# A change to a kernel

A Trainium2 kernel in raw Bass. Each change is traced through the code before it is run; then its result is given, and at the end why.

## The inputs

From the reference program:

~~~python
kernel_name = 'mk_xattn_seq_d1_seqx_r2_d3dc25'
_drawn_inputs = setup_inputs
def setup_inputs(seed: int=0):
    np.random.seed(seed)
    _w = jnp.asarray
    def _rec_inputs():
        import jax
        import jax.numpy as jnp
        _rk = jax.random.key(seed)
        x = -0.0003929 + 0.9999 * jax.random.normal(jax.random.fold_in(_rk, 1), (8, 512, 1024), jnp.float32)
        _lenS = 512 - jax.random.randint(jax.random.fold_in(_rk, 7), (8,), 0, max(1, 512 // 4) + 1, jnp.int32)
        _lenS2 = 512 - jax.random.randint(jax.random.fold_in(_rk, 8), (8,), 0, max(1, 512 // 4) + 1, jnp.int32)
        _ctx_2048P = jax.random.normal(jax.random.fold_in(_rk, 11), (8, 16, 1024), jnp.float32)
        _ctx_2048c = jax.random.dirichlet(jax.random.fold_in(_rk, 511), 0.3 * jnp.ones((16,), jnp.float32), (8, 512))
        _ctx_2048t = jnp.einsum('bsk,bkd->bsd', _ctx_2048c, _ctx_2048P)
        _ctx_2048t = _ctx_2048t * jax.lax.rsqrt(jnp.mean(jnp.square(_ctx_2048t)) + 1e-12) * 0.953939
        ctx_2048 = 2.81802e-05 + 1.00001 * (_ctx_2048t + 0.3 * jax.random.normal(jax.random.fold_in(_rk, 611), (8, 512, 1024), jnp.float32))
        return (x, ctx_2048)
    x, ctx_2048 = _rec_inputs()
    def _L0_xattn_setup():
        import jax, jax.numpy as jnp
        import numpy as np
        B, C1, C2, N = (8, 512, 512, 1024)
        D = C2 // 8
        key = jax.random.key(seed)
        ks = jax.random.split(key, 8)
        s1 = 1.0 / np.sqrt(C1)
        s2 = 1.0 / np.sqrt(C2)
        return {'x1': jax.random.normal(ks[0], (B, C1, N), jnp.float32), 'x2': jax.random.normal(ks[1], (B, C2, N), jnp.float32), 'Wq': jax.random.uniform(ks[2], (D, C1), jnp.float32, -s1, s1), 'bq': jax.random.uniform(ks[3], (D,), jnp.float32, -s1, s1), 'Wk': jax.random.uniform(ks[4], (D, C2), jnp.float32, -s2, s2), 'bk': jax.random.uniform(ks[5], (D,), jnp.float32, -s2, s2), 'Wv': jax.random.uniform(ks[6], (C1, C2), jnp.float32, -s2, s2), 'bv': jax.random.uniform(ks[7], (C1,), jnp.float32, -s2, s2)}
    _L0_xattn_all = _L0_xattn_setup()
    _L0_xattn_in = {k: v for k, v in _L0_xattn_all.items() if k in ('Wq', 'bq', 'Wk', 'bk', 'Wv', 'bv')}
    del _L0_xattn_all
    return {'x': x, 'ctx_2048': ctx_2048, 'L0_xattn_Wq': _L0_xattn_in['Wq'], 'L0_xattn_bq': _L0_xattn_in['bq'], 'L0_xattn_Wk': _L0_xattn_in['Wk'], 'L0_xattn_bk': _L0_xattn_in['bk'], 'L0_xattn_Wv': _L0_xattn_in['Wv'], 'L0_xattn_bv': _L0_xattn_in['bv']}
def setup_inputs(seed=0):
    import zlib
    import numpy as np
    out = dict(_drawn_inputs(seed))
    spreads = {}
    factors = {'L0_xattn_bq': 2.746, 'L0_xattn_bk': 8.0}
    for name, (base, spread) in spreads.items():
        noise = np.random.default_rng([zlib.crc32(name.encode()), seed]).standard_normal(out[name].shape)
        drawn = base * np.exp(spread * noise) if base else spread * noise
        out[name] = jnp.asarray(drawn.astype(out[name].dtype))
    for name, factor in factors.items():
        out[name] = (out[name] * factor).astype(out[name].dtype)
    return out
~~~

## The kernel

This version passes the check below. Lines that stand in the diff are not repeated here, as marked.

~~~python
from contextlib import ExitStack
import concourse.bass as bass
from concourse import mybir
F32 = mybir.dt.float32
F32R = mybir.dt.float32r
ACT = mybir.ActivationFunctionType
ALU = mybir.AluOpType
AX_X = mybir.AxisListType.X
B, C, N, D = 8, 512, 1024, 64
P = 128
KT = C // P
CT = C // P
MT = N // P
HALVES = 2
NH = N // HALVES
NT = NH // P
# ... lines 17 to 25 stand in the diff
            return ctx.enter_context(nc.sbuf_tensor(name, shape, dt))
        def psum(name, shape):
# ... lines 28 to 40 stand in the diff
        k_hh = sb("k_hh", [P, N], F32R)
        k_ll = sb("k_ll", [P, N], F32R)
        cross = sb("cross", [D, N], F32)
        full = sb("full", [D, N], F32)
        o_sb = sb("o_sb", [P, OUTS, NH], F32)
        wv_hi = sb("wv_hi", [P, KT, C], F32R)
# ... lines 47 to 78 stand in the diff
        s_wqlo = sem("s_wqlo")
        s_wvhi = sem("s_wvhi")
        s_wvlo = sem("s_wvlo")
        s_x1hi = sem("s_x1hi")
        s_x1lo_e = sem("s_x1lo_e")
        s_x1lo_o = sem("s_x1lo_o")
        s_x2hi = sem("s_x2hi")
        s_x2lo = sem("s_x2lo")
        s_q = sem("s_q")
        s_k = sem("s_k")
        s_qcross = sem("s_qcross")
        s_kcross = sem("s_kcross")
        s_qsum = sem("s_qsum")
        s_ksum = sem("s_ksum")
        s_qhi = sem("s_qhi")
        s_qlo = sem("s_qlo")
        s_khi = sem("s_khi")
        s_klo = sem("s_klo")
        s_s = sem("s_s")
        s_max = sem("s_max")
# ... lines 99 to 194 stand in the diff
                act.wait_ge(s_k, b + 1)
                cross_rows(1).then_inc(s_kcross, 1)
            def k_high(b):
# ... lines 198 to 286 stand in the diff
        @block.vector
        def _(dve):
            def sub(out, a, hi):
                return nc.vector.tensor_tensor(out, a, hi.bitcast(F32), ALU.subtract)
            def join(bias, slot):
                return nc.vector.scalar_tensor_tensor(
                    out=full[:], in0=s_ps[0:D, slot, :, :].rearrange("p a n -> p (a n)"), scalar=bias[:, 0:1],
                    in1=cross[:], op0=ALU.add, op1=ALU.add)
            def q_sum(b):
                dve.wait_ge(s_qcross, b + 1)
                join(bias_q, 0).then_inc(s_qsum, 1)
            def q_low(b):
                dve.wait_ge(s_qhi, b + 1)
                sub(q_st[D:2 * D, :], full[:], q_st[0:D, :]).then_inc(s_qlo, 1)
            def k_sum(b):
                dve.wait_ge(s_kcross, b + 1)
                join(bias_k, 1).then_inc(s_ksum, 1)
            def k_low(b):
                for half in range(2):
                    dve.wait_ge(s_khi, b * 2 + half + 1)
# ... lines 307 to 313 stand in the diff
                                        AX_X, ALU.max, negate=True).then_inc(s_max, 1)
            def normalise(b, t):
# ... lines 316 to 364 stand in the diff
                if last:
                    out(b, 1, 2)
                    out(b, 1, 3)
# ... lines 368 to 473 stand in the diff
            def v_group(b, m):
                pe.wait_ge(s_acc, b * ACC + m + 1)
                for k in range(KT):
# ... lines 477 to 502 stand in the diff
                pe.wait_ge(s_x2lo, b * KT + KT)
# ... lines 504 to 567 stand in the diff
_INS = ["x", "ctx_2048", "L0_xattn_Wq", "L0_xattn_bq", "L0_xattn_Wk", "L0_xattn_bk", "L0_xattn_Wv", "L0_xattn_bv"]
def kernel(**inputs):
    import numpy as _np
    import concourse.bacc as _bacc
    from concourse import mybir as _mybir
    from concourse.bass_utils import run_bass_kernel_spmd as _run
    nc = _bacc.Bacc("TRN2", target_bir_lowering=False, num_devices=1)
    arrays, args = {}, []
    for name in _INS:
        a = _np.asarray(inputs[name])
        if a.ndim == 2:
            a = a.T
        if name == "L0_xattn_bv":
            a = a.reshape(CT, P).T.reshape(C)
        a = _np.ascontiguousarray(a)
        arrays[f"in_{name}_dram"] = a
        args.append(nc.dram_tensor(f"in_{name}_dram", a.shape, _mybir.dt.from_np(a.dtype), kind="ExternalInput").ap())
    out = nc.dram_tensor("out_dram", (B, C, N), F32, kind="ExternalOutput").ap()
    build(nc, *args, out)
    r = _run(nc, [arrays], core_ids=[0])
    return r.results[0]["out_dram"]
~~~

## The check

Each version is built for the chip and then run in the instruction-level simulator with its race detector on. The run must end, and the outputs must be finite and agree with the reference within bounds. A version can fail by a data race, a semaphore race, a deadlock, NaN or inf, wrong values, a read of memory that it has not written, or a refusal by the build. The simulator fills memory that was never written with NaN and refuses most reads of bytes that still belong to an earlier tile. The race detector takes semaphore waits and drains, with what follows from them, as order. Queue order serves between TensorE's matmuls and transposes, except in the row-tile case below; on another engine it does not order a compute instruction's write after an earlier compute instruction's read, whatever the distance. It also counts as data races, when nothing orders them, two engines on one PSUM bank and 32-partition quadrant, reads included; two matmuls from different row tiles of one tiling mode into one bank and quadrant; and two Pool instructions in which different Q7 cores both read or both write the same 16 partitions, the cores being counted from each operand's start partition. A wait on an engine's compute instruction covers its earlier compute instructions. Most reads of SBUF or PSUM bytes last written under another tensor's name are refused, padding included.

## Change 1, to the kernel above

~~~diff
--- before.py
+++ after.py
@@ -17,9 +17,12 @@
 ST = HALVES * NT
 OG = HALVES * CT
 ACC = MT + OG
-VT = MT // 2
+BANKS = 4
 OUTS = 4
-FREE = 2
+Q = 32
+NQ = P // Q
+PAIRS = MT // 2
+MOVED = NQ * NQ * 16
 def build(nc, x1_d, x2_d, wq_d, bq_d, wk_d, bk_d, wv_d, bv_d, out_d):
     with ExitStack() as ctx:
         def sb(name, shape, dt):
@@ -28,13 +31,14 @@
             return ctx.enter_context(nc.psum_tensor(name, shape, F32))
         def sem(name):
             return ctx.enter_context(nc.semaphore(name))
-        x1 = sb("x1", [P, 2 * KT * N], F32)
-        x2 = sb("x2", [P, 2, N], F32)
+        stage = sb("stage", [P, KT, N], F32)
         xs_hi = sb("xs_hi", [P, KT, N], F32R)
         xs_lo = sb("xs_lo", [P, KT, N], F32R)
         vt_hi = sb("vt_hi", [P, MT, C], F32R)
         vt_lo = sb("vt_lo", [P, MT, C], F32R)
-        probs = sb("probs", [P, NT, N], F32)
+        probs = sb("probs", [P, 2, N], F32)
+        blocks = sb("blocks", [P, N // Q, NT, Q], F32)
+        pt_raw = sb("pt_raw", [P, MT, NH], F32)
         pt_hi = sb("pt_hi", [P, MT, NH], F32R)
         pt_lo = sb("pt_lo", [P, MT, NH], F32R)
         q_st = sb("q_st", [P, N], F32R)
@@ -47,32 +51,30 @@
         wv_lo = sb("wv_lo", [P, KT, C], F32R)
         wq_s = sb("wq_s", [P, KT, P], F32R)
         wk_s = sb("wk_s", [P, KT, P], F32R)
-        ident = sb("ident", [P, P], F32)
         bias_q = sb("bias_q", [D, 1], F32)
         bias_k = sb("bias_k", [D, 1], F32)
         bias_v = sb("bias_v", [P, CT], F32)
         negmax = sb("negmax", [P, ST], F32)
         rowsum = sb("rowsum", [P, ST], F32)
         inv = sb("inv", [P, ST], F32)
-        wv_raw = probs[:, 0:2, :].rearrange("p a (k c) -> p (a k) c", c=C)
-        wq_raw = probs[:, 2, 0:KT * D].rearrange("p (k d) -> p k d", d=D)
-        wk_raw = probs[:, 2, KT * D:2 * KT * D].rearrange("p (k d) -> p k d", d=D)
+        wv_raw = pt_raw[:, 0:KT, :]
+        wq_raw = pt_raw[:, KT, 0:KT * D].rearrange("p (k d) -> p k d", d=D)
+        wk_raw = pt_raw[:, KT, KT * D:2 * KT * D].rearrange("p (k d) -> p k d", d=D)
+        x0_raw = blocks[:].rearrange("p (k a) t r -> p k (a t r)", k=KT)
         x0_hi = pt_hi[:].rearrange("p (k a) n -> p k (a n)", k=KT)
         x0_lo = pt_lo[:].rearrange("p (k a) n -> p k (a n)", k=KT)
-        acc_ps = psum("acc_ps", [P, 2, NH])
+        acc_ps = psum("acc_ps", [P, BANKS, NH])
         s_ps = psum("s_ps", [P, 2, 2, NH])
-        t_ps = psum("t_ps", [P, 2, NH])
         s_wk = sem("s_wk")
         s_wq = sem("s_wq")
         s_bk = sem("s_bk")
         s_bqv = sem("s_bqv")
         s_wv = [sem(f"s_wv_{k}") for k in range(KT)]
-        s_x20 = [sem(f"s_x20_{k}") for k in range(KT)]
-        s_x1 = [sem(f"s_x1_{k}") for k in range(KT)]
-        s_x2 = [sem(f"s_x2_{i}") for i in range(2)]
+        s_x0 = [sem(f"s_x0_{k}") for k in range(KT)]
+        s_in = [sem(f"s_in_{k}") for k in range(KT)]
+        s_res = [sem(f"s_res_{i}") for i in range(OUTS)]
         s_out = [sem(f"s_out_{i}") for i in range(OUTS)]
-        s_id0 = sem("s_id0")
-        s_id = sem("s_id")
+        s_moved = sem("s_moved")
         s_wkhi = sem("s_wkhi")
         s_wklo = sem("s_wklo")
         s_wqhi = sem("s_wqhi")
@@ -99,96 +101,120 @@
         s_exp = sem("s_exp")
         s_inv = sem("s_inv")
         s_norm = sem("s_norm")
-        s_t = sem("s_t")
-        s_thi = sem("s_thi")
-        s_tlo = sem("s_tlo")
+        s_blk = sem("s_blk")
+        s_phi = sem("s_phi")
+        s_plo = sem("s_plo")
+        s_used = sem("s_used")
         s_v = sem("s_v")
         s_vhi = sem("s_vhi")
         s_o = sem("s_o")
         s_acc = sem("s_acc")
         block = ctx.enter_context(nc.Block())
-        def x1_tile(b, k, lo=0, n=N):
-            at = (b % 2) * (KT * N) + (k * N + lo)
-            return x1[:, bass.ds(at, n)]
-        def x2_raw0(k):
-            return x1_tile(1, k)
+        def half_of(b, h):
+            return b * HALVES + h
         @block.sync
         def _(sp):
-            def load_x2(b, k):
-                sp.dma_start(x2[:, k % 2, :], x2_d[b, k * P:(k + 1) * P, :]).then_inc(s_x2[k % 2], 16)
+            def load(src, b, k):
+                sp.dma_start(stage[:, k, :], src[b, k * P:(k + 1) * P, :]).then_inc(s_in[k], 16)
+            def residual(b, h, c):
+                sp.dma_start(o_sb[:, c, :],
+                             x1_d[b, c * P:(c + 1) * P, h * NH:(h + 1) * NH]).then_inc(s_res[c], 16)
+            def next_residual(b, h, c):
+                sp.wait_ge(s_out[c], half_of(b, h) * 16)
+                residual(b, h, c)
             def store(b, h, c):
-                g = h * CT + c
-                sp.wait_ge(s_acc, b * ACC + FREE + MT + g + 1)
+                sp.wait_ge(s_acc, b * ACC + BANKS + MT + h * CT + c + 1)
                 sp.dma_start(out_d[b, c * P:(c + 1) * P, h * NH:(h + 1) * NH],
-                             o_sb[:, g % OUTS, :]).then_inc(s_out[g % OUTS], 16)
+                             o_sb[:, c, :]).then_inc(s_out[c], 16)
+            def move(b, h):
+                sp.wait_ge(s_blk, half_of(b, h) * NT + NT)
+                for i in range(NQ):
+                    src = blocks[i * Q:(i + 1) * Q, :, :, :].rearrange("p (m j) t r -> p j m (t r)", j=NQ)
+                    for j in range(NQ):
+                        sp.dma_start(pt_raw[j * Q:(j + 1) * Q, :, i * P:(i + 1) * P],
+                                     src[:, j, :, :]).then_inc(s_moved, 16)
             def batch(b, last):
-                if not last:
-                    nb = b + 1
-                    sp.wait_ge(s_acc, b * ACC + FREE)
-                    sp.wait_ge(s_x1hi, b * KT + KT)
-                    sp.wait_ge(s_x2lo, b * KT + KT)
+                nb = b + 1
+                if not last:
                     for k in range(KT):
-                        sp.dma_start(x1_tile(nb, k),
-                                     x1_d[nb, k * P:(k + 1) * P, :]).then_inc(s_x1[k], 16)
-                    for k in range(2):
-                        load_x2(nb, k)
-                for h in range(HALVES):
-                    for c in range(CT):
-                        store(b, h, c)
-                        if not last and h == 0 and c in (1, 2):
-                            sp.wait_ge(s_x2lo, b * KT + KT + c)
-                            load_x2(nb, 1 + c)
-            for k in range(KT):
-                rows = slice(k * P, (k + 1) * P)
-                sp.dma_start(x2_raw0(k), x2_d[0, rows, :]).then_inc(s_x20[k], 16)
+                        sp.wait_ge(s_x2lo, b * KT + k + 1)
+                        load(x1_d, nb, k)
+                store(b, 0, 0)
+                move(b, 1)
+                store(b, 0, 1)
+                next_residual(b, 1, 0)
+                if not last:
+                    for k in range(KT):
+                        if k % 2:
+                            sp.wait_ge(s_x1lo_o, b * 2 + 2 + k // 2 + 1)
+                        else:
+                            sp.wait_ge(s_x1lo_e, b * 2 + 2 + k // 2 + 1)
+                        load(x2_d, nb, k)
+                for c in (2, 3):
+                    store(b, 0, c)
+                    next_residual(b, 1, c - 1)
+                store(b, 1, 0)
+                next_residual(b, 1, 3)
+                for c in range(1, CT):
+                    store(b, 1, c)
+                    if not last:
+                        next_residual(nb, 0, c - 1)
+                if not last:
+                    move(nb, 0)
+                    next_residual(nb, 0, CT - 1)
+            for k in range(KT):
+                load(x2_d, 0, k)
                 if k == 0:
                     sp.dma_start(wk_raw, wk_d.rearrange("(k p) d -> p k d", p=P)).then_inc(s_wk, 16)
-                sp.dma_start(wv_raw[:, k, :], wv_d[rows, :]).then_inc(s_wv[k], 16)
-            sp.dma_start(bias_k[:], bk_d.rearrange("(d a) -> d a", a=1)).then_inc(s_bk, 16)
-            for k in range(KT):
-                sp.dma_start(x1_tile(0, k), x1_d[0, k * P:(k + 1) * P, :]).then_inc(s_x1[k], 16)
+                sp.dma_start(x0_raw[:, k, :], x1_d[0, k * P:(k + 1) * P, :]).then_inc(s_x0[k], 16)
                 if k == 0:
                     sp.dma_start(wq_raw, wq_d.rearrange("(k p) d -> p k d", p=P)).then_inc(s_wq, 16)
-                    sp.dma_start(bias_q[:], bq_d.rearrange("(d a) -> d a", a=1)).then_inc(s_bqv, 16)
-                    sp.dma_start(bias_v[:], bv_d.rearrange("(p c) -> p c", p=P)).then_inc(s_bqv, 16)
+            for k in range(KT):
+                sp.dma_start(wv_raw[:, k, :], wv_d[k * P:(k + 1) * P, :]).then_inc(s_wv[k], 16)
+            sp.dma_start(bias_k[:], bk_d.rearrange("(d a) -> d a", a=1)).then_inc(s_bk, 16)
+            sp.dma_start(bias_q[:], bq_d.rearrange("(d a) -> d a", a=1)).then_inc(s_bqv, 16)
+            sp.dma_start(bias_v[:], bv_d.rearrange("(p c) -> p c", p=P)).then_inc(s_bqv, 16)
+            for c in range(CT):
+                residual(0, 0, c)
+            sp.wait_ge(s_wqlo, 1)
+            sp.wait_ge(s_wklo, 1)
+            sp.wait_ge(s_wvlo, KT)
+            move(0, 0)
             with sp.Fori(0, B - 1) as b:
                 batch(b, False)
             batch(B - 1, True)
             for i in range(OUTS):
-                sp.wait_ge(s_out[i], 16 * (B * OG // OUTS + 1))
+                sp.wait_ge(s_out[i], 16 * B * HALVES)
         @block.gpsimd
         def _(pool):
             def low(out, src, hi):
                 return nc.gpsimd.tensor_tensor(out, src, hi.bitcast(F32), ALU.subtract)
-            nc.gpsimd.memset(ident[:], 0.0).then_inc(s_id0, 1)
-            pool.wait_ge(s_id0, 1)
-            nc.gpsimd.affine_select(out=ident[:], in_=ident[:], compare_op=ALU.not_equal, fill=1.0, base=0,
-                                    pattern=[[-1, P]], channel_multiplier=1).then_inc(s_id, 1)
             for k in (0, 2):
                 pool.wait_ge(s_x1hi, k + 1)
-                low(x0_lo[:, k, :], x1_tile(0, k), x0_hi[:, k, :]).then_inc(s_x1lo_e, 1)
+                low(x0_lo[:, k, :], x0_raw[:, k, :], x0_hi[:, k, :]).then_inc(s_x1lo_e, 1)
             with pool.Fori(0, B - 1) as b:
                 for k in (0, 2):
                     pool.wait_ge(s_x1hi, b * KT + KT + k + 1)
-                    low(xs_lo[:, k, :], x1_tile(b + 1, k), xs_hi[:, k, :]).then_inc(s_x1lo_e, 1)
+                    low(xs_lo[:, k, :], stage[:, k, :], xs_hi[:, k, :]).then_inc(s_x1lo_e, 1)
                 for k in range(KT):
                     pool.wait_ge(s_x2hi, b * KT + KT + k + 1)
-                    low(xs_lo[:, k, :], x2[:, k % 2, :], xs_hi[:, k, :]).then_inc(s_x2lo, 1)
+                    low(xs_lo[:, k, :], stage[:, k, :], xs_hi[:, k, :]).then_inc(s_x2lo, 1)
         @block.scalar
         def _(act):
             def copy(out, in_):
                 return nc.scalar.activation(out, in_, ACT.Copy)
             def round_x1(b, k):
-                act.wait_ge(s_x1[k], (b + 1) * 16)
-                copy(xs_hi[:, k, :], x1_tile(b, k)).then_inc(s_x1hi, 1)
+                act.wait_ge(s_in[k], b * 32)
+                copy(xs_hi[:, k, :], stage[:, k, :]).then_inc(s_x1hi, 1)
             def round_x2(b, k):
-                act.wait_ge(s_x2[k % 2], (b * 2 + k // 2 - 1) * 16)
-                copy(xs_hi[:, k, :], x2[:, k % 2, :]).then_inc(s_x2hi, 1)
+                act.wait_ge(s_in[k], b * 32 + 16)
+                copy(xs_hi[:, k, :], stage[:, k, :]).then_inc(s_x2hi, 1)
             def cross_rows(slot):
                 return copy(cross[:], s_ps[D:2 * D, slot, :, :].rearrange("p a n -> p (a n)"))
-            def q_post(b):
+            def q_cross(b):
                 act.wait_ge(s_q, b + 1)
                 cross_rows(0).then_inc(s_qcross, 1)
+            def q_high(b):
                 act.wait_ge(s_qsum, b + 1)
                 copy(q_st[0:D, :], full[:]).then_inc(s_qhi, 1)
             def k_cross(b):
@@ -198,89 +224,91 @@
                 act.wait_ge(s_ksum, b + 1)
                 for half in range(2):
                     copy(k_hh[half * D:(half + 1) * D, :], full[:]).then_inc(s_khi, 1)
-            def exp(b, t):
+            def exp(b, t, first=False):
                 act.wait_ge(s_max, b * ST + t + 1)
-                nc.scalar.activation(probs[:, t % NT, :], s_ps[:, t % 2, :, :].rearrange("p a n -> p (a n)"),
+                if not first:
+                    act.wait_ge(s_blk, b * ST + t - 1)
+                nc.scalar.activation(probs[:, t % 2, :], s_ps[:, t % 2, :, :].rearrange("p a n -> p (a n)"),
                                      ACT.Exp, bias=negmax[:, t:t + 1],
                                      accum_out=rowsum[:, t:t + 1]).then_inc(s_exp, 1)
             def v_hi(b, m):
                 act.wait_ge(s_v, b * MT + m + 1)
-                copy(vt_hi[:, m, :], acc_ps[:, m % 2, :]).then_inc(s_vhi, 1)
-            def t_hi(b, h, m):
-                act.wait_ge(s_t, b * 2 * MT + h * MT + m + 1)
-                copy(pt_hi[:, m, :], t_ps[:, m % 2, :]).then_inc(s_thi, 1)
+                copy(vt_hi[:, m, :], acc_ps[:, m % BANKS, :]).then_inc(s_vhi, 1)
+            def p_hi(b, h, j, first=False):
+                if j == 0:
+                    act.wait_ge(s_moved, half_of(b, h) * MOVED + MOVED)
+                if not first:
+                    if j < PAIRS - 1:
+                        act.wait_ge(s_used, half_of(b, h) * (PAIRS - 1) - (PAIRS - 1) + j + 1)
+                    else:
+                        act.wait_ge(s_o, half_of(b, h) * CT)
+                copy(pt_hi[:, 2 * j:2 * j + 2, :], pt_raw[:, 2 * j:2 * j + 2, :]).then_inc(s_phi, 1)
+            def v_phase_tail(b, first=False):
+                p_hi(b, 0, 0, first)
+                v_hi(b, 5)
+                p_hi(b, 0, 1, first)
+                exp(b, 4)
+                v_hi(b, 6)
+                p_hi(b, 0, 2, first)
+                v_hi(b, 7)
+                p_hi(b, 0, 3, first)
             def batch(b, last):
                 nb = b + 1
                 if not last:
                     round_x1(nb, 0)
-                for m in range(VT, MT):
-                    t_hi(b, 0, m)
-                exp(b, 4)
+                exp(b, 5)
                 if not last:
                     round_x1(nb, 1)
-                exp(b, 5)
-                if not last:
                     round_x1(nb, 2)
+                exp(b, 6)
+                if not last:
                     round_x1(nb, 3)
-                exp(b, 6)
                 exp(b, 7)
                 if not last:
-                    q_post(nb)
-                    round_x2(nb, 0)
-                    round_x2(nb, 1)
-                for m in range(MT):
-                    t_hi(b, 1, m)
-                    if not last and m == 3:
-                        round_x2(nb, 2)
-                    if not last and m == 6:
-                        round_x2(nb, 3)
+                    q_cross(nb)
+                    q_high(nb)
+                    for k in range(KT):
+                        round_x2(nb, k)
+                for j in range(PAIRS):
+                    p_hi(b, 1, j)
                 if last:
                     return
                 k_cross(nb)
                 k_high(nb)
                 for t in range(NT):
                     exp(nb, t)
-                for m in range(MT):
+                for m in range(5):
                     v_hi(nb, m)
-                    if m >= MT - VT:
-                        t_hi(nb, 0, m - (MT - VT))
-            for k in range(KT):
-                act.wait_ge(s_x20[k], 16)
-                copy(xs_hi[:, k, :], x2_raw0(k)).then_inc(s_x2hi, 1)
+                v_phase_tail(nb)
+            for k in range(KT):
+                act.wait_ge(s_in[k], 16)
+                copy(xs_hi[:, k, :], stage[:, k, :]).then_inc(s_x2hi, 1)
                 if k == 0:
                     act.wait_ge(s_wk, 16)
                     copy(wk_s[:, :, 0:D], wk_raw).then_inc(s_wkhi, 1)
+                act.wait_ge(s_x0[k], 16)
+                copy(x0_hi[:, k, :], x0_raw[:, k, :]).then_inc(s_x1hi, 1)
+                if k == 0:
+                    act.wait_ge(s_wq, 16)
+                    copy(wq_s[:, :, 0:D], wq_raw).then_inc(s_wqhi, 1)
+            for k in range(KT):
                 act.wait_ge(s_wv[k], 16)
                 copy(wv_hi[:, k, :], wv_raw[:, k, :]).then_inc(s_wvhi, 1)
-            def round_x0(k):
-                act.wait_ge(s_x1[k], 16)
-                copy(x0_hi[:, k, :], x1_tile(0, k)).then_inc(s_x1hi, 1)
-            act.wait_ge(s_wq, 16)
-            copy(wq_s[:, :, 0:D], wq_raw).then_inc(s_wqhi, 1)
-            round_x0(0)
-            k_cross(0)
+                if k == 1:
+                    k_cross(0)
+            k_high(0)
+            q_cross(0)
+            q_high(0)
             v_hi(0, 0)
-            round_x0(1)
             v_hi(0, 1)
-            round_x0(2)
-            k_high(0)
-            round_x0(3)
+            exp(0, 0, first=True)
+            exp(0, 1, first=True)
             v_hi(0, 2)
-            q_post(0)
+            exp(0, 2)
+            exp(0, 3)
             v_hi(0, 3)
             v_hi(0, 4)
-            act.wait_ge(s_wqlo, 1)
-            act.wait_ge(s_wklo, 1)
-            act.wait_ge(s_wvlo, KT)
-            exp(0, 0)
-            exp(0, 1)
-            v_hi(0, 5)
-            exp(0, 2)
-            exp(0, 3)
-            v_hi(0, 6)
-            v_hi(0, 7)
-            for m in range(VT):
-                t_hi(0, 0, m)
+            v_phase_tail(0, first=True)
             with act.Fori(0, B - 1) as b:
                 batch(b, False)
             batch(B - 1, True)
@@ -307,7 +335,7 @@
                     sub(k_ll[half * D:(half + 1) * D, :], full[:], k_hh[0:D, :]).then_inc(s_klo, 1)
             def low_x1(b, k):
                 dve.wait_ge(s_x1hi, b * KT + k + 1)
-                sub(xs_lo[:, k, :], x1_tile(b, k), xs_hi[:, k, :]).then_inc(s_x1lo_o, 1)
+                sub(xs_lo[:, k, :], stage[:, k, :], xs_hi[:, k, :]).then_inc(s_x1lo_o, 1)
             def neg_max(b, t):
                 dve.wait_ge(s_s, b * ST + t + 1)
                 nc.vector.tensor_reduce(negmax[:, t:t + 1], s_ps[:, t % 2, :, :].rearrange("p a n -> p (a n)"),
@@ -316,49 +344,68 @@
                 dve.wait_ge(s_exp, b * ST + t + 1)
                 nc.vector.reciprocal(inv[:, t:t + 1], rowsum[:, t:t + 1]).then_inc(s_inv, 1)
                 dve.wait_ge(s_inv, b * ST + t + 1)
-                nc.vector.tensor_scalar(probs[:, t % NT, :], probs[:, t % NT, :], inv[:, t:t + 1], None,
+                nc.vector.tensor_scalar(probs[:, t % 2, :], probs[:, t % 2, :], inv[:, t:t + 1], None,
                                         ALU.mult).then_inc(s_norm, 1)
+            def turn(b, t, first=False):
+                h, i = t // NT, t % NT
+                if i == 0 and not first:
+                    dve.wait_ge(s_moved, half_of(b, h) * MOVED)
+                dve.wait_ge(s_norm, b * ST + t + 1)
+                nc.vector.transpose(blocks[:, :, i, :],
+                                    probs[:, t % 2, :].rearrange("p (j r) -> p j r", r=Q)).then_inc(s_blk, 1)
             def v_lo(b, m):
                 dve.wait_ge(s_vhi, b * MT + m + 1)
-                sub(vt_lo[:, m, :], acc_ps[:, m % 2, :], vt_hi[:, m, :]).then_inc(s_acc, 1)
-            def t_lo(b, h, m):
-                dve.wait_ge(s_thi, b * 2 * MT + h * MT + m + 1)
-                sub(pt_lo[:, m, :], t_ps[:, m % 2, :], pt_hi[:, m, :]).then_inc(s_tlo, 1)
+                sub(vt_lo[:, m, :], acc_ps[:, m % BANKS, :], vt_hi[:, m, :]).then_inc(s_acc, 1)
+            def p_lo(b, h, j):
+                dve.wait_ge(s_phi, half_of(b, h) * PAIRS + j + 1)
+                sub(pt_lo[:, 2 * j:2 * j + 2, :], pt_raw[:, 2 * j:2 * j + 2, :],
+                    pt_hi[:, 2 * j:2 * j + 2, :]).then_inc(s_plo, 1)
             def out(b, h, c):
-                g = h * CT + c
-                dve.wait_ge(s_o, b * OG + g + 1)
-                dve.wait_ge(s_out[g % OUTS], (b * HALVES + h + 1) * 16)
+                dve.wait_ge(s_o, b * OG + h * CT + c + 1)
+                dve.wait_ge(s_res[c], half_of(b, h) * 16 + 16)
                 nc.vector.scalar_tensor_tensor(
-                    out=o_sb[:, g % OUTS, :], in0=acc_ps[:, g % 2, :], scalar=bias_v[:, c:c + 1],
-                    in1=x1_tile(b, c, h * NH, NH), op0=ALU.add, op1=ALU.add).then_inc(s_acc, 1)
+                    out=o_sb[:, c, :], in0=acc_ps[:, c % BANKS, :], scalar=bias_v[:, c:c + 1],
+                    in1=o_sb[:, c, :], op0=ALU.add, op1=ALU.add).then_inc(s_acc, 1)
+            def v_phase_tail(b):
+                p_lo(b, 0, 0)
+                v_lo(b, 5)
+                p_lo(b, 0, 1)
+                neg_max(b, 4)
+                v_lo(b, 6)
+                normalise(b, 4)
+                p_lo(b, 0, 2)
+                turn(b, 4)
+                v_lo(b, 7)
+                p_lo(b, 0, 3)
             def batch(b, last):
                 nb = b + 1
-                neg_max(b, 4)
-                for m in range(VT, MT):
-                    t_lo(b, 0, m)
                 neg_max(b, 5)
-                normalise(b, 4)
+                normalise(b, 5)
+                turn(b, 5)
+                neg_max(b, 6)
+                if not last:
+                    low_x1(nb, 1)
+                normalise(b, 6)
+                turn(b, 6)
                 out(b, 0, 0)
-                if not last:
-                    low_x1(nb, 1)
-                neg_max(b, 6)
-                normalise(b, 5)
+                neg_max(b, 7)
                 if not last:
                     low_x1(nb, 3)
-                neg_max(b, 7)
-                normalise(b, 6)
+                normalise(b, 7)
+                turn(b, 7)
                 out(b, 0, 1)
-                normalise(b, 7)
-                if not last:
+                if not last:
+                    dve.wait_ge(s_klo, nb * 2)
                     q_sum(nb)
                     q_low(nb)
                 out(b, 0, 2)
-                for m in range(MT - 1):
-                    t_lo(b, 1, m)
+                for j in range(PAIRS - 1):
+                    p_lo(b, 1, j)
                 out(b, 0, 3)
-                t_lo(b, 1, MT - 1)
+                p_lo(b, 1, PAIRS - 1)
                 out(b, 1, 0)
                 if not last:
+                    dve.wait_ge(s_qlo, nb + 1)
                     k_sum(nb)
                     k_low(nb)
                 out(b, 1, 1)
@@ -368,106 +415,99 @@
                     return
                 neg_max(nb, 0)
                 out(b, 1, 2)
+                normalise(nb, 0)
                 neg_max(nb, 1)
-                normalise(nb, 0)
+                turn(nb, 0)
+                normalise(nb, 1)
+                turn(nb, 1)
                 neg_max(nb, 2)
-                normalise(nb, 1)
+                normalise(nb, 2)
+                turn(nb, 2)
                 out(b, 1, 3)
                 neg_max(nb, 3)
-                normalise(nb, 2)
                 normalise(nb, 3)
-                for m in range(MT):
+                turn(nb, 3)
+                for m in range(5):
                     v_lo(nb, m)
-                    if m >= MT - VT:
-                        t_lo(nb, 0, m - (MT - VT))
-            for i in range(OUTS):
-                nc.vector.memset(o_sb[:, i, 0:1], 0.0).then_inc(s_out[i], 16)
-            nc.vector.memset(negmax[:], 0.0).then_inc(s_acc, FREE)
-            nc.vector.memset(rowsum[:], 0.0).then_inc(s_tlo, FREE)
+                v_phase_tail(nb)
+            nc.vector.memset(negmax[:], 0.0).then_inc(s_acc, BANKS)
             for k in range(KT):
                 dve.wait_ge(s_x2hi, k + 1)
-                sub(xs_lo[:, k, :], x2_raw0(k), xs_hi[:, k, :]).then_inc(s_x2lo, 1)
+                sub(xs_lo[:, k, :], stage[:, k, :], xs_hi[:, k, :]).then_inc(s_x2lo, 1)
                 if k == 0:
                     dve.wait_ge(s_wkhi, 1)
                     sub(wk_s[:, :, D:2 * D], wk_raw, wk_s[:, :, 0:D]).then_inc(s_wklo, 1)
+                    dve.wait_ge(s_wqhi, 1)
+                    sub(wq_s[:, :, D:2 * D], wq_raw, wq_s[:, :, 0:D]).then_inc(s_wqlo, 1)
+                if k % 2:
+                    dve.wait_ge(s_x1hi, k + 1)
+                    sub(x0_lo[:, k, :], x0_raw[:, k, :], x0_hi[:, k, :]).then_inc(s_x1lo_o, 1)
+            for k in range(KT):
                 dve.wait_ge(s_wvhi, k + 1)
                 sub(wv_lo[:, k, :], wv_raw[:, k, :], wv_hi[:, k, :]).then_inc(s_wvlo, 1)
-            def low_x0(k):
-                dve.wait_ge(s_x1hi, k + 1)
-                sub(x0_lo[:, k, :], x1_tile(0, k), x0_hi[:, k, :]).then_inc(s_x1lo_o, 1)
-            dve.wait_ge(s_wqhi, 1)
-            sub(wq_s[:, :, D:2 * D], wq_raw, wq_s[:, :, 0:D]).then_inc(s_wqlo, 1)
-            dve.wait_ge(s_bk, 16)
+                if k == 1:
+                    dve.wait_ge(s_bk, 16)
+                    k_sum(0)
+            k_low(0)
             dve.wait_ge(s_bqv, 2 * 16)
-            k_sum(0)
-            v_lo(0, 0)
-            low_x0(1)
-            v_lo(0, 1)
-            k_low(0)
-            low_x0(3)
-            v_lo(0, 2)
+            dve.wait_ge(s_klo, 2)
             q_sum(0)
             q_low(0)
-            v_lo(0, 3)
-            v_lo(0, 4)
+            v_lo(0, 0)
+            v_lo(0, 1)
             neg_max(0, 0)
             neg_max(0, 1)
             normalise(0, 0)
-            v_lo(0, 5)
+            dve.wait_ge(s_x1lo_e, 2)
+            turn(0, 0, first=True)
             normalise(0, 1)
+            turn(0, 1)
+            v_lo(0, 2)
             neg_max(0, 2)
             neg_max(0, 3)
             normalise(0, 2)
-            v_lo(0, 6)
+            turn(0, 2)
             normalise(0, 3)
-            v_lo(0, 7)
-            for m in range(VT):
-                t_lo(0, 0, m)
+            turn(0, 3)
+            v_lo(0, 3)
+            v_lo(0, 4)
+            v_phase_tail(0)
             with dve.Fori(0, B - 1) as b:
                 batch(b, False)
             batch(B - 1, True)
         @block.tensor
         def _(pe):
-            def project_tile(weights, hi, lo, slot, k):
+            def project_tile(weights, hi, lo, slot, k, by_rows=False):
                 for part, x in enumerate((hi, lo)):
                     for h in range(HALVES):
-                        mm = nc.tensor.matmul(s_ps[:, slot, h, :], weights[:, k, :],
-                                              x[:, k, h * NH:(h + 1) * NH],
+                        cols = x[:, k, h * NH:(h + 1) * NH]
+                        if by_rows:
+                            cols = cols.rearrange("p (i t r) -> p t i r", i=NQ, t=NT)
+                        mm = nc.tensor.matmul(s_ps[:, slot, h, :], weights[:, k, :], cols,
                                               start=(k == 0 and part == 0), stop=(k == KT - 1 and part == 1))
                 return mm
             def scores(t):
+                rows = q_st[:, t * P:(t + 1) * P]
                 for h in range(HALVES):
                     cols = slice(h * NH, (h + 1) * NH)
-                    nc.tensor.matmul(s_ps[:, t % 2, h, :], q_st[:, t * P:(t + 1) * P], k_hh[:, cols],
-                                     start=True, stop=False)
-                    mm = nc.tensor.matmul(s_ps[:, t % 2, h, :], q_st[:, t * P:(t + 1) * P], k_ll[:, cols],
-                                          start=False, stop=True)
+                    nc.tensor.matmul(s_ps[:, t % 2, h, :], rows, k_hh[:, cols], start=True, stop=False)
+                    mm = nc.tensor.matmul(s_ps[:, t % 2, h, :], rows, k_ll[:, cols], start=False, stop=True)
                 mm.then_inc(s_s, 1)
-            def scores_next(b, t):
+            def scores_first(b, t):
                 if t == 0:
                     pe.wait_ge(s_qsum, b + 1)
                     pe.wait_ge(s_qlo, b + 1)
                     pe.wait_ge(s_klo, b * 2 + 2)
-                elif t == 1:
+                else:
                     pe.wait_ge(s_ksum, b + 1)
-                else:
-                    pe.wait_ge(s_exp, b * ST + t - 1)
                 scores(t)
-            def scores_here(b, t):
+            def scores_next(b, t):
                 pe.wait_ge(s_exp, b * ST + t - 1)
                 scores(t)
-            def turn(b, h, m):
-                if m == 0:
-                    pe.wait_ge(s_norm, b * ST + (h + 1) * NT)
-                pe.wait_ge(s_tlo, b * 2 * MT + h * MT + m + 1)
-                for i in range(NT):
-                    mm = nc.tensor.transpose(t_ps[:, m % 2, i * P:(i + 1) * P],
-                                             probs[:, i, m * P:(m + 1) * P], ident[:])
-                mm.then_inc(s_t, 1)
             def v_tile(m, k):
                 cols = slice(m * P, (m + 1) * P)
                 for x, w in ((xs_hi, wv_hi), (xs_hi, wv_lo), (xs_lo, wv_hi)):
-                    mm = nc.tensor.matmul(acc_ps[:, m % 2, :], x[:, k, cols], w[:, k, :],
+                    mm = nc.tensor.matmul(acc_ps[:, m % BANKS, :], x[:, k, cols], w[:, k, :],
                                           start=(k == 0 and w is wv_hi and x is xs_hi),
                                           stop=(k == KT - 1 and x is xs_lo))
                 return mm
@@ -477,26 +517,28 @@
                     mm = v_tile(m, k)
                 mm.then_inc(s_v, 1)
             def out_part(b, h, c, m):
-                g = h * CT + c
                 if m == 0:
-                    pe.wait_ge(s_acc, b * ACC + MT + g + 1)
+                    pe.wait_ge(s_acc, b * ACC + MT + h * CT + c + 1)
                 if c == 0:
                     if h == 0 and m == MT - 1:
-                        pe.wait_ge(s_acc, b * ACC + FREE + MT)
-                    pe.wait_ge(s_tlo, b * 2 * MT + FREE + h * MT + m + 1)
+                        pe.wait_ge(s_acc, b * ACC + BANKS + MT)
+                    if m % 2 == 0:
+                        pe.wait_ge(s_plo, half_of(b, h) * PAIRS + m // 2 + 1)
                 cols = slice(c * P, (c + 1) * P)
                 for v, p in ((vt_hi, pt_hi), (vt_hi, pt_lo), (vt_lo, pt_hi)):
-                    mm = nc.tensor.matmul(acc_ps[:, g % 2, :], v[:, m, cols], p[:, m, :],
+                    mm = nc.tensor.matmul(acc_ps[:, c % BANKS, :], v[:, m, cols], p[:, m, :],
                                           start=(m == 0 and v is vt_hi and p is pt_hi),
                                           stop=(m == MT - 1 and v is vt_lo))
                 if m == MT - 1:
                     mm.then_inc(s_o, 1)
+                elif c == CT - 1 and m % 2:
+                    mm.then_inc(s_used, 1)
             def q_next(b):
                 pe.wait_ge(s_exp, b * ST - 1)
                 pe.wait_ge(s_x1lo_e, b * 2 + 2)
                 pe.wait_ge(s_x1lo_o, b * 2 + 2)
                 for k in range(KT):
-                    mm = project_tile(wq_s, xs_hi, xs_lo, 0, k)
+                    mm = project_tile(wq_s, xs_hi, xs_lo, 0, k, by_rows=True)
                 mm.then_inc(s_q, 1)
             def k_next(b):
                 pe.wait_ge(s_exp, b * ST)
@@ -504,64 +546,64 @@
                 for k in range(KT):
                     mm = project_tile(wk_s, xs_hi, xs_lo, 1, k)
                 mm.then_inc(s_k, 1)
+            def v_phase_tail(b):
+                for m in range(3, MT):
+                    v_group(b, m)
+                    if m == 5:
+                        scores_next(b, 4)
+                scores_next(b, 5)
             def batch(b, last):
                 nb = b + 1
                 for c in range(CT):
                     for m in range(MT):
-                        if c < 2 and m % 4 == 0:
-                            scores_here(b, NT + 2 * c + m // 4)
-                        if c == 2 and m == 0 and not last:
+                        if (c, m) == (0, 4):
+                            scores_next(b, 6)
+                        if (c, m) == (1, 0):
+                            scores_next(b, 7)
+                        if (c, m) == (2, 0) and not last:
                             q_next(nb)
                         out_part(b, 0, c, m)
-                        if c == 0 and m < MT - VT:
-                            turn(b, 0, VT + m)
-                        if c == CT - 1:
-                            turn(b, 1, m)
                 for c in range(CT):
                     for m in range(MT):
                         if not last:
-                            if c == 1 and m == 0:
+                            if (c, m) == (1, 0):
                                 k_next(nb)
-                            if (c, m) in ((2, 4), (3, 0), (3, 4)):
-                                scores_next(nb, 2 * c + m // 4 - 5)
+                            if (c, m) == (2, 4):
+                                scores_first(nb, 0)
+                            if (c, m) == (3, 0):
+                                scores_first(nb, 1)
+                            if (c, m) == (3, 4):
+                                scores_next(nb, 2)
                         out_part(b, 1, c, m)
                 if last:
                     return
                 scores_next(nb, 3)
-                for m in range(MT):
+                for m in range(3):
                     v_group(nb, m)
-                    if m >= MT - VT:
-                        turn(nb, 0, m - (MT - VT))
-            pe.wait_ge(s_id, 1)
+                v_phase_tail(nb)
             pe.wait_ge(s_wklo, 1)
-            pe.wait_ge(s_acc, FREE)
             for k in range(KT):
                 pe.wait_ge(s_x2lo, k + 1)
                 mk = project_tile(wk_s, xs_hi, xs_lo, 1, k)
                 if k == KT - 1:
                     mk.then_inc(s_k, 1)
+                if k == 0:
+                    pe.wait_ge(s_wqlo, 1)
+                pe.wait_ge((s_x1lo_e, s_x1lo_o)[k % 2], k // 2 + 1)
+                mq = project_tile(wq_s, x0_hi, x0_lo, 0, k, by_rows=True)
+            mq.then_inc(s_q, 1)
+            pe.wait_ge(s_acc, 1)
+            for k in range(KT):
                 pe.wait_ge(s_wvlo, k + 1)
-                for m in range(2):
-                    mv = v_tile(m, k)
-                    if k == KT - 1:
-                        mv.then_inc(s_v, 1)
+                mv = v_tile(0, k)
+            mv.then_inc(s_v, 1)
+            v_group(0, 1)
+            scores_first(0, 0)
+            scores_first(0, 1)
             v_group(0, 2)
-            pe.wait_ge(s_wqlo, 1)
-            for k in range(KT):
-                pe.wait_ge((s_x1lo_e, s_x1lo_o)[k % 2], k // 2 + 1)
-                mq = project_tile(wq_s, x0_hi, x0_lo, 0, k)
-            mq.then_inc(s_q, 1)
-            v_group(0, 3)
-            v_group(0, 4)
-            scores_next(0, 0)
-            scores_next(0, 1)
-            v_group(0, 5)
             scores_next(0, 2)
             scores_next(0, 3)
-            v_group(0, 6)
-            v_group(0, 7)
-            for m in range(VT):
-                turn(0, 0, m)
+            v_phase_tail(0)
             with pe.Fori(0, B - 1) as b:
                 batch(b, False)
             batch(B - 1, True)
~~~

### Trace

1. The diff, hunk by hunk.
- Constants: `BANKS = 4`, `Q = 32`, `NQ = 4`, `PAIRS = 4`, `MOVED = 256`; `ST = 8`, `ACC = 16` stay.
- SBUF: `stage`, `blocks`, `pt_raw` are new; `probs` has 2 slots; `ident`, `x1`, `x2` go, and in PSUM `t_ps`. Raw weights alias `pt_raw`, `x0_raw` aliases `blocks`. `acc_ps` has 4 banks.
- Semaphores: `s_in`, `s_x0`, `s_res`, `s_moved`, `s_blk`, `s_phi`, `s_plo`, `s_used`.
- Sync: `load`, `residual`, `move` (16 SBUF-to-SBUF DMAs), new store order.
- Pool and ScalarE read `stage`; `p_hi` replaces `t_hi`; `exp` waits on `s_blk`.
- VectorE: `turn` is a block transpose, `p_lo`, in-place `out`, new `s_klo`/`s_qlo` waits; two memsets removed.
- TensorE: `by_rows` column order, transposes removed, `s_used`, new prologue.

2. Space. SBUF per partition in KiB: `stage` 16, `xs` 32, `vt` 32, `probs` 8, `blocks` 16, `pt_raw` 16, `pt` 32, five 4 KiB tensors 20, `o_sb` 8, `wv` 16, `wq_s`/`wk_s` 4. That is 200 plus small tensors, against about 208 usable by the Trainium skill's page "SBUF — State Buffer". PSUM is 4 + 4 = 8 banks, exactly full.

3. Layout. After `by_rows`, column t·128 + i·32 + r of a half holds query n = i·128 + t·32 + r. `turn` gives `blocks[32i + c, jb, t, r]` = prob(query 32i + r of tile t, key 32·jb + c). `move` takes jb = 4m + j to `pt_raw[32j + c, m, i*128 + t*32 + r]`: key 128m + 32j + c, column n. Natural order returns. Every view keeps partitions in dim 0; each DMA side is [32, 8, 128]. The transposed `blocks[:, :, i, :]` and its input are both [128, 32, 32] fp32, so the 32×32 blocks coincide with the inner dim.

4. `s_moved`: can later increments meet a wait? Sixteen DMAs give 256 per move, and both waits (`half_of * MOVED + MOVED`, `half_of * MOVED`) are full multiples. `move` n+1 waits `s_blk >= 4(n+1)+4`; those turns start with `dve.wait_ge(s_moved, (n+1)*256)`. ScalarE's own wait in `p_hi(0,0,0)` precedes `exp(0,4)`, which feeds `turn(0,4..7)`; `p_hi(b,1,*)` precedes `exp(nb,0)`. Both waits are therefore passed before the next move issues.

5. `blocks`. First writer under that name is the `x0_raw` DMA. `turn(0,0, first=True)` overwrites it after `dve.wait_ge(s_x1lo_e, 2)` (Pool readers, which waited `s_x1hi`), and the `s_x1lo_o` readers are covered through the Q projection, `s_q` and the scores chain. Later `i == 0` turns wait for the previous move: `turn(0,4)` 256, `turn(1,0)` 512.

6. `pt_raw`. `move(0,0)` follows `s_wqlo`, `s_wklo`, `s_wvlo >= 4`. `move(b,1)` waits `s_blk >= 8b+8`, `turn(b,7)`, which stands after `p_lo(b,0,3)` on VectorE; a wait covers earlier instructions, and each `p_lo` waited for its `p_hi`. `move(nb,0)` waits for `turn(nb,3)`, after `p_lo(b,1,3)`.

7. `pt_hi`/`pt_lo`. `s_used` rises at c = 3, m = 1, 3, 5 (m = 7 gives `s_o`): 3 per half. `p_hi(0,1,j)` waits 1, 2, 3, then `s_o >= 4`; `p_hi(7,1,0)` waits 45 − 3 + 1 = 43, the first increment of half 14. With `first=True`, the `x0_hi` readers are covered by `s_moved`, downstream of `s_q`; the Pool reads precede the projection's waits.

8. `probs`. `exp(b,t)` waits `s_blk >= 8b+t-1`, i.e. `turn(t-2)`, same slot. `turn` waits `s_norm`. The dropped `rowsum` memset is harmless if `accum_out` overwrites; the passing code reused `rowsum` each batch without clearing and got right values, which shows it does.

9. `stage` and `xs`. `s_in[k]`: 16 after the prologue, x1 of batch b at 32b, x2 at 32b+16; waits match. `load(x1)` waits `s_x2lo >= 4b+k+1`; `load(x2)` waits the x1 low counts (b = 0: 3, 3, 4, 4). `round_x1(nb,0)` overwrites `xs_hi` after `v_hi(b,7)` waited `s_v`, covering K and V matmuls. `round_x2` follows `q_cross(nb)` waiting `s_q`; Pool inherits this through `s_x2hi`. Could `s_x2lo` be ambiguous? VectorE gives 1–4, Pool later ones only after loads gated by those.

10. `acc_ps` and `o_sb`. `s_acc` starts at 4; `v_lo(b,m)` reaches 16b+5+m, `out` g reaches 16b+13+g. `v_group` waits 16b+m+1, the drain four groups back, same bank; `out_part` waits 16b+9+g, for g = 0 `v_lo(b,4)` in bank 0. `store` waits 16b+13+g. The read of `vt_lo[m]` for m = 5, 6 is covered by `s_plo` (`p_lo(0,1)` after `v_lo 5`, `p_lo(0,2)` after `v_lo 6`, waited at m = 2, 4); m = 7 by 16b+12. `residual` waits `s_out[c] >= 16·half`, and each `store(.,c)` is issued before it; the final wait 256 equals 16 stores.

11. `s_ps`, `cross`, `full`. Prologue K (slot 1) and Q (slot 0) use separate banks. `q_cross(0)` writes `cross` after `k_high` waited `s_ksum`. `q_sum` writes `full` after `s_klo >= 2`, which also covers `k_high`. In the loop `k_cross(nb)` follows `q_high`'s `s_qsum` wait and `q_cross(nb)` follows `k_high(b)`. `scores_first(0,1)` waits `s_ksum`; `q_next` waits `s_exp >= 8nb-1` (`exp(b,6)`, slot 0). `neg_max` and `exp` on one bank are ordered by `s_max`. The rewrite of `q_st` follows `s_q`, after scores 7 in TensorE order. The body of `k_next` between its waits and lines of `k_high` are left out.

12. Deadlock, prologue. TensorE `scores_next(0,2)` needs `exp(0,0)`, which needs only `v_hi 0,1` and `neg_max 0`. `exp(0,2)` needs `turn(0,0)`; `neg_max(0,3)` needs `exp(0,1)`. `v_group` 4, 5 need `s_acc` 5, 6, reached early. `v_hi 5`, `exp 4`, `v_group 7` (`v_lo 3`) all resolve; `move(0,0)` needs `turn(0,3)` only.

13. Deadlock, loop. `exp(b,5)` needs `round_x1(nb,0)`, loaded first by Sync. Scores 6 at (0,4) need `exp 4`; `out(b,0,0)` needs `p_lo` of half 0 and a prologue residual. Sync: `store(0,0)`, `move(b,1)` after `turn 7`, `store(0,1)`, x2 loads, `store(0,2)`, `store(0,3)`. `out(b,0,3)` stands after `p_lo(b,1,0..2)`, which need `p_hi`, hence `round_x2`, hence x2 loads, issued before `store(0,2)`. `out(b,1,0)` has its residual; (1,1) follows `store(0,2)`, (1,2) `store(0,3)`, (1,3) `store(1,0)`. `k_next` needs Pool only. `out(b,1,2)` needs `exp(nb,..)` nowhere except scores 1 at (3,0), which waits `s_ksum`. `out(b,1,3)` needs scores 2, hence `exp(nb,0)`, available. `move(nb,0)` follows `store(1,3)`; `turn(nb,3)` needs nothing from Sync. No cycle appears.

14. Neighbours on VectorE. `q_low` and `k_low` read two SBUF inputs both starting at partition 0. `neg_max(nb,t)` rewrites `negmax[t]` long after `normalise(b,t)` waited `s_exp`; `inv[t]` after `turn` waited `s_norm`.

15. Weighing. No traced access lacks an order and the counts agree on first and last trips. The riskiest new access is `move` overwriting `pt_raw` while sharing `s_moved` across sixteen DMAs, closed by `sp.wait_ge(s_blk, half_of(b, h) * NT + NT)`. Residual risk lies in the builder accepting the strided 3-D transpose and the `by_rows` operand. The version is expected to pass.

Verdict before the run: it passes the check (chance of passing: 66 in 100).

### Result

The version passed the check.

## Why change 1 passed

A near version failed with a data race:

~~~text
RaceCondition: Single-core race (core 0)
WRITE(full) without proper synchronization with prior op READ(full) which is DVE instruction #16, but this WRITE is only synchronized with DVE instructions through #12.
Prior Instruction I-646 : DVE TensorTensor wait:S[s_khi]>=2 out=[dt.float32r@k_ll_set+65536:[[1024, 64], [1, 1024]]] in=[dt.float32@full_set:[[1024, 64], [1, 1024]], dt.float32@k_hh_set:[[1024, 64], [1, 1024]]] op=AluOpType.subtract  update:S[s_klo]++1
[cut]
~~~

From that version to this one:

~~~diff
--- before.py
+++ after.py
@@ -396,4 +396,5 @@
                 out(b, 0, 1)
                 if not last:
+                    dve.wait_ge(s_klo, nb * 2)
                     q_sum(nb)
                     q_low(nb)
@@ -405,4 +406,5 @@
                 out(b, 1, 0)
                 if not last:
+                    dve.wait_ge(s_qlo, nb + 1)
                     k_sum(nb)
                     k_low(nb)
@@ -449,4 +451,5 @@
             k_low(0)
             dve.wait_ge(s_bqv, 2 * 16)
+            dve.wait_ge(s_klo, 2)
             q_sum(0)
             q_low(0)
~~~

The weakest place is `full` in the VectorE prologue. `k_low(0)` reads it twice, and `q_sum(0)` then overwrites it through `join`. The check's rule decides: outside TensorE, queue order does not order a compute instruction's write after an earlier compute instruction's read, so a wait or an explicit drain must.

In the earlier kernel the Q projection waited on `s_x1lo_o` from `low_x0(3)`, which stood after `k_low(0)`. The chain `s_q`, `s_qcross` carried that order to `q_sum(0)`. The change moves the Q projection into the K loop, ahead of `k_low(0)`, and that cover goes.

The near version's message fits. I-646 waits `s_khi>=2`, reads `full` and writes `k_ll`. Counting the prologue from the `negmax` memset, `k_sum(0)` is #12 and the second `k_low` subtract is #16. The writer's line is cut; it is likely `q_sum(0)`, the next `join`. Its `s_qcross` wait reaches back, through `k_high(0)` and its `s_ksum` wait, only to `k_sum(0)`, which is #12.

`dve.wait_ge(s_klo, 2)` waits for both subtracts, and through `s_khi` for both `k_high` copies, before `full` is rewritten.

The Trainium skill's page "VectorE: DVE Perf Modes" reports stale data for a same-engine read after a write. It does not say whether this write after a read harms a chip (not run).

The trace in hindsight. Step 11 decided it: "`q_sum` writes `full` after `s_klo >= 2`". Step 15 ranked `move` riskier.

False, without effect on the outcome:
- Step 11, "are left out": `k_next` and `k_high` are printed whole.
- Step 12, "needs `turn(0,3)` only": Sync first waits `s_wqlo`, `s_wklo` and `s_wvlo`.
- Step 13, "a prologue residual": that holds for b = 0 only; later batches take the one that `next_residual(nb, 0, c - 1)` loads in the batch before.
- Step 13, "needs Pool only": `k_next` also waits `s_exp >= b * ST`.
- Step 13, "except scores 1 at (3,0)": that follows the c = 2 group; `out(b,1,2)` depends on scores 0 at (2,4).
- Step 13, "needs nothing from Sync": `turn(nb,3)` follows `out(b,1,3)`, which waits `s_res[3]`.

Step 8 inferred that `accum_out` overwrites. The pass settles that, the strided transpose and `by_rows` for build and simulator only.

To carry over. When a change moves a producer earlier in a hand-synchronised prologue, recheck each scratch buffer that one non-TensorE engine reads and then rewrites. The order may have come from a semaphore chain that no longer passes through the last read, so follow the writer's waits back and see whether they reach it.
